# A change to a kernel

A Trainium2 kernel in raw Bass for eight cores. Each change is traced through the code before it is run; then its result is given, and at the end why.

## The inputs

From the reference program:

~~~python
kernel_name = 'mk_adj_ffn_d1_adj_r2_beff75'
_drawn_inputs = setup_inputs
def setup_inputs(seed: int=0):
    np.random.seed(seed)
    _w = jnp.asarray
    def _rec_inputs():
        import jax
        import jax.numpy as jnp
        _gk = jax.random.key(seed)
        x = -0.0002928 + 1 * jax.random.normal(jax.random.fold_in(_gk, 1), (4096, 256), jnp.float32)
        _a = jax.random.bernoulli(jax.random.fold_in(_gk, 2), 0.000488281, (4096, 4096))
        _a = jnp.logical_or(_a, jnp.swapaxes(_a, -1, -2))
        _a = jnp.logical_or(_a, jnp.eye(4096, dtype=bool))
        _af = _a.astype(jnp.float32)
        _af = _af * jax.random.uniform(jax.random.fold_in(_gk, 3), (4096, 4096), jnp.float32, 0.05, 5.41998)
        adj = _af
        return (x, adj)
    x, adj = _rec_inputs()
    def _L0_gnn_setup():
        import jax, jax.numpy as jnp
        import numpy as np
        N = 4096
        D = 256
        EPS = 1e-12
        key = jax.random.key(seed)
        k1, k2 = jax.random.split(key)
        cur = jax.random.normal(k1, (N, D), dtype=jnp.float32)
        incidence_m = jax.random.normal(k2, (N, N), dtype=jnp.float32)
        return {'cur': cur, 'incidence_m': incidence_m}
    _L0_gnn_all = _L0_gnn_setup()
    _L0_gnn_in = {k: v for k, v in _L0_gnn_all.items() if k in ()}
    del _L0_gnn_all
    def _L0_ffn_setup():
        import jax, jax.numpy as jnp
        import numpy as np
        MAX_THRESHOLD = 0.25
        B, S, D, E = (8, 2048, 256, 8)
        key = jax.random.key(seed)
        ks = jax.random.split(key, 5)
        scale = 1.0 / np.sqrt(D)
        return {'inputs': jax.random.normal(ks[0], (B, S, D), dtype=jnp.float32), 'W_gate': jax.random.normal(ks[1], (D, E), dtype=jnp.float32) * scale, 'b_gate': jnp.zeros((E,), dtype=jnp.float32), 'W_thr': jax.random.normal(ks[2], (D, 1), dtype=jnp.float32) * scale, 'b_thr': jnp.zeros((1,), dtype=jnp.float32), 'W_exp': jax.random.normal(ks[3], (E, D, D), dtype=jnp.float32) * scale, 'b_exp': jnp.zeros((E, D), dtype=jnp.float32)}
    _L0_ffn_all = _L0_ffn_setup()
    _L0_ffn_in = {k: v for k, v in _L0_ffn_all.items() if k in ('W_gate', 'b_gate', 'W_thr', 'b_thr', 'W_exp', 'b_exp')}
    del _L0_ffn_all
    return {'x': x, 'adj': adj, 'L0_ffn_W_gate': _L0_ffn_in['W_gate'], 'L0_ffn_b_gate': _L0_ffn_in['b_gate'], 'L0_ffn_W_thr': _L0_ffn_in['W_thr'], 'L0_ffn_b_thr': _L0_ffn_in['b_thr'], 'L0_ffn_W_exp': _L0_ffn_in['W_exp'], 'L0_ffn_b_exp': _L0_ffn_in['b_exp']}
def setup_inputs(seed=0):
    import zlib
    import numpy as np
    out = dict(_drawn_inputs(seed))
    spreads = {'L0_ffn_b_gate': (0.0, 0.1), 'L0_ffn_b_exp': (0.0, 0.1)}
    factors = {}
    for name, (base, spread) in spreads.items():
        noise = np.random.default_rng([zlib.crc32(name.encode()), seed]).standard_normal(out[name].shape)
        drawn = base * np.exp(spread * noise) if base else spread * noise
        out[name] = jnp.asarray(drawn.astype(out[name].dtype))
    for name, factor in factors.items():
        out[name] = (out[name] * factor).astype(out[name].dtype)
    return out
~~~

## The kernel

This version passes the check below. Parts that the changes do not touch are left out, as marked.

~~~python
from contextlib import ExitStack
import numpy as np
import concourse.bass as bass
import concourse.mybir as mybir
from concourse.bass_utils import run_bass_kernel_spmd
F32 = mybir.dt.float32
F32R = mybir.dt.float32r
BF16 = mybir.dt.bfloat16
ALU = mybir.AluOpType
ACT = mybir.ActivationFunctionType
AX = mybir.AxisListType
P = 128
CORES = 8
N = 4096
D = 256
E = 8
LN_EPS = 1e-5
NORM_EPS = 1e-12
MAX_THRESHOLD = 0.25
ROWS = N // CORES
G = ROWS // P
J = N // P
DH = D // P
ONES = 2
DX = D + ONES
NG = E + 1
NGP = NG + 1
PAIR = 2
PAIRS = E // PAIR
W_QUARTERS = 4
B_LOW = 32
B_ROWS = B_LOW + PAIRS
ROW_PAIR = 2
STAT = 3
SHARED = 3
JOINED = SHARED
CHUNK = 2
CHUNKS = J // CHUNK
WIDTH = CHUNK * SHARED * P
TILE = 1024
TILE_BLOCKS = TILE // P
TILES = J // TILE_BLOCKS
SIZE = [WIDTH] * CHUNKS + [TILE] * TILES
STEPS = len(SIZE)
FIRST_UNIT = [sum(SIZE[:s]) // P for s in range(STEPS + 1)]
RING = 24
ADJ_RING = 4
X_RING = 8
def place(s):
    first = FIRST_UNIT[s] % RING * P
    assert first + SIZE[s] <= RING * P
    return slice(first, first + SIZE[s])
def steps_over(s):
    return min(n for n in range(s + 1) if FIRST_UNIT[n] >= FIRST_UNIT[s + 1] - RING)
BATCHES = (tuple(range(SHARED)), (JOINED,))
EXPERTS = [(g, q) for batch in BATCHES for q in range(PAIRS) for g in batch]
LAST = len(EXPERTS) - 1
TILE_LOAD_AT = (1, 3, 5, 7)
OTHERS_LOAD_AT = 6
OWN_LOAD_AT = 10
W_LOAD_AT = (13, 15)
SIGNS_AT = (2, 4, 6, 7)
COUNT_JOINED_AT = 7
BOUND_JOINED_AT = 9
INVERSE_JOINED_AT = 11
DIAG_AT = 10
SPREAD_AT = 9
SCALE_MASK_AT = (11, 11, 13, 14)
JOIN_AT = (12, 12, 14, 15)
GATE_HIGH_AT = 8
GATE_LOW_AT = 8
B_HIGH_AT = 9
B_LOW_AT = 12
WARM_UP = 24
TURN_AT = (24, 28)
def build_program():
    nc = bass.Bass("TRN2", target_bir_lowering=False)
    x_all = nc.dram_tensor("x_all", [P, J // ROW_PAIR, D * ROW_PAIR], F32, kind="ExternalInput").ap()
    x_own = nc.dram_tensor("x_own", [P, G, D], F32, kind="ExternalInput").ap()
    adj_shared = nc.dram_tensor("adj_shared", [P, CHUNKS, WIDTH], F32, kind="ExternalInput").ap()
    adj_joined = nc.dram_tensor("adj_joined", [P, TILES, TILE], F32, kind="ExternalInput").ap()
    w_exp = nc.dram_tensor("w_exp", [P, DH, E * D], F32, kind="ExternalInput").ap()
    b_exp = nc.dram_tensor("b_exp", [PAIRS, PAIR * D], F32, kind="ExternalInput").ap()
    gate = nc.dram_tensor("gate", [P, DH, NG], F32, kind="ExternalInput").ap()
    gate_b = nc.dram_tensor("gate_b", [1, NG], F32, kind="ExternalInput").ap()
    out = nc.dram_tensor("out", [P, G, D], F32, kind="ExternalOutput").ap()
    with ExitStack() as ctx:
        def sb(name, shape, dt=F32):
            return ctx.enter_context(nc.sbuf_tensor(name, shape, dt))
        def sem(name):
            return ctx.enter_context(nc.semaphore(name))
# ... lines 92 to 95 left out
        xn_lo = sb("xn_lo", [P, J, D], F32R)
# ... lines 97 to 100 left out
        w_lo = sb("w_lo", [P, DH, E * D], F32R)
        scratch = sb("scratch", [P, J * P], BF16)
        idle_in = scratch[:, 0:512]
        signs = scratch
        mask_scaled = scratch[:, :].bitcast(F32)
        work = sb("work", [P, SHARED, D])
        b_in = work[:, :, :].rearrange("p g d -> p (g d)")[:, 0:PAIR * D]
        rows = b_in.rearrange("p (q i) -> p q i", q=PAIRS)
        b_parts = sb("b_parts", [P, PAIR * D], F32R)
        b_rows = sb("b_rows", [P, PAIRS, P], F32R)
        stats0 = sb("stats0", [P, J, STAT])
        rstd0 = sb("rstd0", [P, J])
        shift0 = sb("shift0", [P, J])
        ident = sb("ident", [P, P])
        ones = sb("ones", [P, P])
        ones_16 = sb("ones_16", [P, P], BF16)
# ... lines 117 to 120 left out
        x1 = sb("x1", [P, G, D])
# ... lines 122 to 140 left out
        minus_top = sb("minus_top", [P, G])
        expd = sb("expd", [P, G, NG])
        total = sb("total", [P, G])
        thr_bias = sb("thr_bias", [P, G])
        weight = sb("weight", [P, G, E])
        wsum = sb("wsum", [P, 3, G])
        weight_n = sb("weight_n", [P, G, E])
        bank = [ctx.enter_context(nc.psum_tensor(f"bank{k}", [P, 512], F32)) for k in range(8)]
        agg = [bank[0], bank[2], bank[4], bank[6]]
        agg_m = [bank[1], bank[3], bank[5]]
        idle_out = bank[7][:, :]
        sign_sum = bank[7][:, 0:ONES]
        inv_spread = bank[7][:, P:2 * P]
        turned = [bank[k][:, 0:D] for k in (7, 0, 1, 7)]
        gate_out = [bank[3][:, 0:SHARED * 2 * NGP], bank[7][:, D:D + 2 * NGP]]
        FFN_BANKS = (2, 4, 5, 0, 1, 3)
        LAST_BANK = 6
        x_landed = [sem(f"x_landed{k}") for k in range(CHUNKS)]
        adj_landed = [sem(f"adj_landed{s}") for s in range(STEPS)]
        w_landed = [sem(f"w_landed{q}") for q in range(W_QUARTERS)]
        own_landed = sem("own_landed")
        gate_landed = sem("gate_landed")
        gate_zeroed = sem("gate_zeroed")
        gate_b_landed = sem("gate_b_landed")
        b_landed = sem("b_landed")
# ... lines 166 to 183 left out
        joined = sem("joined")
        w_hi_ready = sem("w_hi_ready")
        w_lo_ready = sem("w_lo_ready")
        gate_hi_ready = sem("gate_hi_ready")
        gate_lo_ready = sem("gate_lo_ready")
        b_zeroed = sem("b_zeroed")
        rows_step = sem("rows_step")
        b_rows_ready = sem("b_rows_ready")
        b_hi_ready = sem("b_hi_ready")
        b_parts_ready = sem("b_parts_ready")
        bound_joined = sem("bound_joined")
        bounded = sem("bounded")
        inverse_joined = sem("inverse_joined")
        inverse_ready = sem("inverse_ready")
# ... lines 198 to 202 left out
        added = sem("added")
# ... lines 204 to 213 left out
        logits_ready = sem("logits_ready")
# ... lines 215 to 220 left out
        weights_ready = sem("weights_ready")
        experts_ready = sem("experts_ready")
        combined = sem("combined")
        CONSTS = 7
        DEV_STEPS = 4
        def blocks_of(k):
            return slice(k * CHUNK, (k + 1) * CHUNK)
        def arrived(s):
            return adj_in[:, s % ADJ_RING, :] if s < CHUNKS else adj_tile[:, s - CHUNKS, :]
        def x_landing(k):
            return x_in[:, k % X_RING, :]
        def x_chunk(k):
            return x_landing(k).rearrange("p (d t) -> p t d", t=ROW_PAIR)
        def groups_of(b):
            return slice(BATCHES[b][0], BATCHES[b][-1] + 1)
        def combined_by(n):
            return PAIR * (n + 1)
        def w_place(q):
            return x_in[:, 2 * q:2 * q + 2, :].rearrange("p k e -> p (k e)")
        def w_quarter(t, q):
            h, part = divmod(q, 2)
            return t[:, h, part * TILE:(part + 1) * TILE]
        block = ctx.enter_context(nc.Block())
        @block.sync
        def _(sp):
            def load_x(k):
                if k >= X_RING:
                    sp.wait_ge(xn_lo_ready, k - X_RING + 1)
                sp.dma_start(x_landing(k), x_all[:, k, :]).then_inc(x_landed[k], 16)
            def load_adj(k):
                if k >= ADJ_RING:
                    sp.wait_ge(adj_lo_ready, k - ADJ_RING + 1)
                    sp.wait_ge(mask_ready, k - ADJ_RING + 1)
                sp.dma_start(arrived(k), adj_shared[:, k, :]).then_inc(adj_landed[k], 16)
            def load_tile(i):
                sp.dma_start(arrived(CHUNKS + i), adj_joined[:, i, :]).then_inc(adj_landed[CHUNKS + i], 16)
            def load_w(q):
                sp.wait_ge(xn_lo_ready, CHUNKS - X_RING + 2 * q + 2)
                sp.dma_start(w_place(q), w_quarter(w_exp, q)).then_inc(w_landed[q], 16)
            load_x(0)
            for k in range(CHUNKS):
                if k + 1 < CHUNKS:
                    load_x(k + 1)
                load_adj(k)
                if k in TILE_LOAD_AT:
                    load_tile(TILE_LOAD_AT.index(k))
                if k in W_LOAD_AT:
                    load_w(W_LOAD_AT.index(k))
                if k == OTHERS_LOAD_AT:
                    sp.wait_ge(b_zeroed, 1)
                    for row in (0, B_LOW):
                        sp.dma_start(b_in[row:row + PAIRS, :], b_exp).then_inc(b_landed, 16)
                    sp.wait_ge(gate_zeroed, 1)
                    sp.dma_start(gate_raw[:, :, 0:NG], gate).then_inc(gate_landed, 16)
                    sp.dma_start(gate_bias[:, :], gate_b.to_broadcast([P, NG])).then_inc(gate_b_landed, 16)
                if k == OWN_LOAD_AT:
                    sp.dma_start(x1[:, :, :], x_own).then_inc(own_landed, 16)
            for q in range(len(W_LOAD_AT), W_QUARTERS):
                load_w(q)
            for g in range(G):
                sp.wait_ge(combined, combined_by(EXPERTS.index((g, PAIRS - 1))))
                sp.dma_start(out[:, g, :], x1[:, g, :]).then_inc(stored, 16)
            sp.wait_ge(stored, 16 * G)
        @block.gpsimd
        def _(pool):
            nc.gpsimd.memset(minus_half[:, :], -0.5).then_inc(const_step, 1)
            nc.gpsimd.memset(sign_bias[:, :], -2.0 ** -120).then_inc(const_step, 1)
            nc.gpsimd.memset(ones[:, :], 1.0).then_inc(const_step, 1)
            nc.gpsimd.memset(ones_16[:, :], 1.0).then_inc(const_step, 1)
            nc.gpsimd.memset(half_16[:, 0:ONES], 0.5).then_inc(const_step, 1)
            nc.gpsimd.memset(half_16[:, ONES:2 * ONES], N / 2 / P).then_inc(const_step, 1)
            nc.gpsimd.memset(xn_hi[:, :, D:DX].bitcast(F32), 1.0).then_inc(ones_ready, 1)
            nc.gpsimd.memset(ident[:, :], 0.0)
            nc.gpsimd.memset(gate_raw[:, :, :], 0.0).then_inc(gate_zeroed, 1)
            nc.gpsimd.memset(b_in, 0.0).then_inc(b_zeroed, 1)
            def deviations(k):
                b = blocks_of(k)
                done = DEV_STEPS * k
                pool.wait_ge(stats0_done, k + 1)
                nc.gpsimd.tensor_scalar(rstd0[:, b], stats0[:, b, 2], 1 / D, LN_EPS, ALU.mult, ALU.add).then_inc(dev0_step, 1)
                nc.gpsimd.tensor_scalar(shift0[:, b], stats0[:, b, 1], -1.0, 0.0, ALU.mult, ALU.add).then_inc(dev0_step, 1)
                pool.wait_ge(dev0_step, done + 2)
                nc.gpsimd.tensor_tensor(rstd0[:, b], rstd0[:, b], minus_half[:, b], ALU.pow).then_inc(dev0_step, 1)
                pool.wait_ge(dev0_step, done + 3)
                nc.gpsimd.tensor_tensor(shift0[:, b], shift0[:, b], rstd0[:, b], ALU.mult).then_inc(dev0_step, 1)
            def b_low():
                part = b_parts[B_LOW:B_ROWS, :]
                pool.wait_ge(b_hi_ready, 1)
                pool.wait_ge(dev0_step, DEV_STEPS * (B_LOW_AT + 1))
                nc.gpsimd.tensor_tensor(part, b_in[B_LOW:B_ROWS, :], part.bitcast(F32), ALU.subtract).then_inc(b_parts_ready, 1)
                pool.wait_ge(b_parts_ready, 1)
            def pick_rows():
                pool.wait_ge(b_parts_ready, 1)
                nc.gpsimd.memset(rows, 0.0).then_inc(rows_step, 1)
                for i, row in enumerate((0, B_LOW)):
                    pool.wait_ge(rows_step, i + 1)
                    nc.gpsimd.affine_select(out=rows, in_=rows, compare_op=ALU.not_equal, fill=1.0, base=-row,
                                            pattern=[[-1, PAIRS], [0, P]], channel_multiplier=1).then_inc(rows_step, 1)
            def inverse_norms(groups):
                return nc.gpsimd.tensor_tensor(inv_norm[:, groups], count_least[:, groups],
                                               minus_half[:, 0:groups.stop - groups.start], ALU.pow)
            def inverse_deviation(g):
                pool.wait_ge(var_ready, g + 1)
                nc.gpsimd.tensor_scalar(rstd[:, g:g + 1], mean_var[:, g, 1:2], LN_EPS, None, ALU.add).then_inc(eps_added, 1)
                pool.wait_ge(eps_added, g + 1)
                nc.gpsimd.tensor_tensor(rstd[:, g:g + 1], rstd[:, g:g + 1], minus_half[:, 0:1], ALU.pow).then_inc(rstd_ready, 1)
            for k in range(CHUNKS):
                deviations(k)
                if k == 4:
                    nc.gpsimd.affine_select(out=ident[:, :], in_=ident[:, :], compare_op=ALU.not_equal, fill=1.0, base=0,
                                            pattern=[[-1, P]], channel_multiplier=1).then_inc(const_step, 1)
                if k == INVERSE_JOINED_AT:
                    pool.wait_ge(bound_joined, 1)
                    inverse_norms(slice(JOINED, G)).then_inc(inverse_joined, 1)
                if k == B_LOW_AT:
                    b_low()
            pick_rows()
            pool.wait_ge(bounded, SHARED)
            inverse_norms(groups_of(0)).then_inc(inverse_ready, 1)
            for g in range(G):
                inverse_deviation(g)
        @block.scalar
        def _(act):
            def high(s):
                if s < CHUNKS:
                    act.wait_ge(adj_landed[s], 16)
                else:
                    act.wait_ge(joined, s - CHUNKS + 1)
                if steps_over(s):
                    act.wait_ge(step_done, steps_over(s))
                nc.scalar.activation(adj_hi[:, place(s)], arrived(s), ACT.Copy).then_inc(adj_hi_ready, 1)
            def normalise_x(k):
                act.wait_ge(dev0_step, DEV_STEPS * (k + 1))
                for t in range(CHUNK):
                    j = k * CHUNK + t
                    part = x_chunk(k)[:, t, :]
                    nc.scalar.activation(part, part, ACT.Identity, bias=shift0[:, j:j + 1], scale=rstd0[:, j:j + 1]
                                         ).then_inc(xn_ready, 1)
                act.wait_ge(xn_ready, (k + 1) * CHUNK)
                nc.scalar.activation(xn_hi[:, blocks_of(k), 0:D], x_chunk(k), ACT.Copy).then_inc(xn_hi_ready, 1)
            def signs_of(i):
                act.wait_ge(adj_landed[CHUNKS + i], 16)
                if i == 0:
                    act.wait_ge(step_done, 1)
                nc.scalar.activation(signs[:, i * TILE:(i + 1) * TILE], arrived(CHUNKS + i), ACT.Sign,
                                     bias=sign_bias[:, 0:1], scale=2.0 ** 100).then_inc(signs_ready, 1)
            def gate_high():
                act.wait_ge(gate_landed, 16)
                nc.scalar.activation(gate_hi, gate_raw[:, :, :], ACT.Copy).then_inc(gate_hi_ready, 1)
            def b_high():
                act.wait_ge(b_landed, 32)
                nc.scalar.activation(b_parts[:, :], b_in, ACT.Copy).then_inc(b_hi_ready, 1)
            def pair_rows():
                act.wait_ge(rows_step, 3)
                nc.scalar.activation(b_rows[:, :, :], rows, ACT.Copy).then_inc(b_rows_ready, 1)
            def w_high(q):
                act.wait_ge(w_landed[q], 16)
                nc.scalar.activation(w_quarter(w_hi, q), w_place(q), ACT.Copy).then_inc(w_hi_ready, 1)
            def turn_high(g):
                act.wait_ge(x2_turned, g + 1)
                nc.scalar.activation(x2_hi[:, g, :], turned[g], ACT.Copy).then_inc(x2_hi_ready, 1)
            def exponents(b):
                act.wait_ge(top_ready, b + 1)
                for g in BATCHES[b]:
                    nc.scalar.activation(expd[:, g, 0:E], logits[:, g, 0:E], ACT.Exp, bias=minus_top[:, g:g + 1],
                                         accum_out=total[:, g:g + 1])
                nc.scalar.activation(expd[:, groups_of(b), E:NG], logits[:, groups_of(b), E:NG], ACT.Tanh, scale=-0.5
                                     ).then_inc(exp_ready, 1)
            def choose(b):
                act.wait_ge(bias_ready, b + 1)
                for g in BATCHES[b]:
                    nc.scalar.activation(weight[:, g, :], expd[:, g, 0:E], ACT.Relu, bias=thr_bias[:, g:g + 1],
                                         scale=2 / MAX_THRESHOLD, accum_out=wsum[:, 0, g:g + 1]).then_inc(chosen, 1)
            act.wait_ge(const_step, 2)
            nc.scalar.activation(table_out[:, :], sign_bias[:, :], ACT.Exp)
            high(0)
            for k in range(CHUNKS):
                normalise_x(k)
                if k + 1 < CHUNKS:
                    high(k + 1)
# ... lines 401 to 403 left out
                    gate_high()
                if k == B_HIGH_AT:
                    b_high()
            w_high(0)
            w_high(1)
            high(CHUNKS)
            pair_rows()
            w_high(2)
            high(CHUNKS + 1)
            w_high(3)
            high(CHUNKS + 2)
            high(CHUNKS + 3)
            for g in BATCHES[0]:
                turn_high(g)
            exponents(0)
            choose(0)
            turn_high(JOINED)
            exponents(1)
            choose(1)
        @block.vector
        def _(dve):
            def statistics_x(k):
                dve.wait_ge(x_landed[k], 16)
                pair = stats0[:, blocks_of(k), :].rearrange("p t i -> p (t i)")
                nc.vector.bn_stats(pair, x_landing(k)).then_inc(stats0_done, 1)
            def low_x(k):
                dve.wait_ge(xn_hi_ready, k + 1)
                nc.vector.tensor_tensor(xn_lo[:, blocks_of(k), :], x_chunk(k), xn_hi[:, blocks_of(k), 0:D].bitcast(F32),
                                        ALU.subtract).then_inc(xn_lo_ready, 1)
            def masks(k):
                dve.wait_ge(adj_landed[k], 16)
                if steps_over(k):
                    dve.wait_ge(step_done, steps_over(k))
                nc.vector.tensor_scalar(mask[:, place(k)], arrived(k), 0.0, None, ALU.is_gt).then_inc(mask_ready, 1)
            def low(s):
                dve.wait_ge(adj_hi_ready, s + 1)
# ... lines 440 to 443 left out
            def bound_joined_count():
                dve.wait_ge(sign_sum_ready, 1)
                nc.vector.tensor_scalar(count_least[:, JOINED:G], sign_sum[:, 0:1], NORM_EPS ** 2, None, ALU.max
                                        ).then_inc(bound_joined, 1)
            def diagonal():
                dve.wait_ge(const_step, CONSTS)
                dve.wait_ge(inverse_joined, 1)
                nc.vector.tensor_scalar(inv_diag[:, :], ident[:, :], inv_norm[:, JOINED:G], None, ALU.mult
                                        ).then_inc(diag_ready, 1)
            def blocks(t):
                return t.rearrange("p (b r) -> p b r", r=P)
            def scaled(i):
                return mask_scaled[:, i % 2 * TILE:(i % 2 + 1) * TILE]
# ... lines 457 to 463 left out
            def join(i):
                dve.wait_ge(mask_scaled_ready, i + 1)
                nc.vector.tensor_tensor(arrived(CHUNKS + i), arrived(CHUNKS + i), scaled(i), ALU.add).then_inc(joined, 1)
            def w_low(q):
                dve.wait_ge(w_hi_ready, q + 1)
                nc.vector.tensor_tensor(w_quarter(w_lo, q), w_place(q), w_quarter(w_hi, q).bitcast(F32), ALU.subtract
                                        ).then_inc(w_lo_ready, 1)
            def gate_low():
                dve.wait_ge(gate_hi_ready, 1)
                nc.vector.tensor_tensor(gate_lo, gate_raw[:, :, :], gate_hi.bitcast(F32), ALU.subtract
                                        ).then_inc(gate_lo_ready, 1)
            def bound_counts():
                dve.wait_ge(step_done, CHUNKS)
                for g in BATCHES[0]:
                    nc.vector.tensor_scalar(count_least[:, g:g + 1], agg_m[g][:, D:D + 1], NORM_EPS ** 2, None, ALU.max
                                            ).then_inc(bounded, 1)
            def counts():
                for g in BATCHES[0]:
                    nc.vector.tensor_copy(count[:, g:g + 1], agg_m[g][:, D:D + 1]).then_inc(counted, 1)
# ... lines 483 to 495 left out
            def inverse_degree_joined():
                dve.wait_ge(step_done, STEPS)
                nc.vector.reciprocal(inv_degree[:, JOINED:G], agg[JOINED][:, D:D + 1]).then_inc(inv_degree_ready, 1)
# ... lines 499 to 503 left out
            def add_masked(g):
                dve.wait_ge(masked_scale_ready, 1)
                dve.wait_ge(added_first, g + 1)
                nc.vector.scalar_tensor_tensor(x1[:, g, :], agg_m[g][:, 0:D], masked_scale[:, g:g + 1], x1[:, g, :],
                                               ALU.mult, ALU.add).then_inc(added, 1)
            def add_joined():
                dve.wait_ge(inv_degree_ready, 2)
                nc.vector.scalar_tensor_tensor(x1[:, JOINED, :], agg[JOINED][:, 0:D], inv_degree[:, JOINED:G],
                                               x1[:, JOINED, :], ALU.mult, ALU.add).then_inc(added, 1)
            def statistics(g):
                dve.wait_ge(added, g + 1)
                nc.vector.bn_stats(stats[:, g, :], x1[:, g, :]).then_inc(stats_ready, 1)
            def variance(g):
                dve.wait_ge(stats_ready, g + 1)
                nc.vector.bn_aggr(mean_var[:, g, :], stats[:, g, :]).then_inc(var_ready, 1)
            def normalise(g):
                dve.wait_ge(rstd_ready, g + 1)
                if g == 0:
                    dve.wait_ge(b_rows_ready, 1)
                if g == JOINED:
                    dve.wait_ge(x2_turned, 1)
                nc.vector.tensor_scalar(work[:, g % SHARED, :], x1[:, g, :], mean_var[:, g, 0:1], rstd[:, g:g + 1],
                                        ALU.subtract, ALU.mult).then_inc(xn2_ready, 1)
            def turn_low(g):
                dve.wait_ge(x2_hi_ready, g + 1)
                nc.vector.tensor_tensor(x2_lo[:, g, :], turned[g], x2_hi[:, g, :].bitcast(F32), ALU.subtract
                                        ).then_inc(x2_lo_ready, 1)
            def top(b):
                groups, n = groups_of(b), len(BATCHES[b])
                if b == 0:
                    dve.wait_ge(gate_b_landed, 16)
                dve.wait_ge(gate_ready, b + 1)
                products = gate_out[b].rearrange("p (g e) -> p g e", g=n)
                nc.vector.tensor_tensor(logits_lo[:, groups, :], products[:, :, NGP:NGP + NG],
                                        gate_bias[:, :].unsqueeze(1).to_broadcast([P, n, NG]), ALU.add
                                        ).then_inc(logits_lo_ready, 1)
                dve.wait_ge(logits_lo_ready, b + 1)
                nc.vector.tensor_tensor(logits[:, groups, :], products[:, :, 0:NG], logits_lo[:, groups, :], ALU.add
                                        ).then_inc(logits_ready, 1)
                dve.wait_ge(logits_ready, b + 1)
                nc.vector.tensor_reduce(minus_top[:, groups], logits[:, groups, 0:E], AX.X, ALU.max, negate=True
                                        ).then_inc(top_ready, 1)
            def thresholds(b):
                groups = groups_of(b)
                dve.wait_ge(exp_ready, b + 1)
                nc.vector.scalar_tensor_tensor(thr_bias[:, groups], expd[:, groups, E], 1.0, total[:, groups],
                                               ALU.subtract, ALU.mult).then_inc(bias_ready, 1)
            def weights(b):
                groups = groups_of(b)
                dve.wait_ge(chosen, groups.stop)
                nc.vector.scalar_tensor_tensor(wsum[:, 1, groups], wsum[:, 0, groups], 0.0, wsum[:, 0, groups],
                                               ALU.is_equal, ALU.add).then_inc(guarded, 1)
                dve.wait_ge(guarded, b + 1)
                nc.vector.reciprocal(wsum[:, 2, groups], wsum[:, 1, groups]).then_inc(inv_wsum_ready, 1)
                dve.wait_ge(inv_wsum_ready, b + 1)
                for g in BATCHES[b]:
                    nc.vector.tensor_scalar(weight_n[:, g, :], weight[:, g, :], wsum[:, 2, g:g + 1], None, ALU.mult
                                            ).then_inc(weights_ready, 1)
            def combine(n):
                g, q = EXPERTS[n]
                dve.wait_ge(weights_ready, g + 1)
                for i in range(PAIR):
                    e = q * PAIR + i
                    products = bank[FFN_BANKS[n % len(FFN_BANKS)]][:, i * D:(i + 1) * D]
                    if n == LAST:
                        products = bank[LAST_BANK if i else FFN_BANKS[n % len(FFN_BANKS)]][:, 0:D]
                        dve.wait_ge(experts_ready, n + i + 1)
                    elif i == 0:
                        dve.wait_ge(experts_ready, n + 1)
                    if i:
                        dve.wait_ge(combined, PAIR * n + 1)
                    elif (g, q - 1) in EXPERTS:
                        dve.wait_ge(combined, combined_by(EXPERTS.index((g, q - 1))))
                    nc.vector.scalar_tensor_tensor(x1[:, g, :], products, weight_n[:, g, e:e + 1], x1[:, g, :],
                                                   ALU.mult, ALU.add).then_inc(combined, 1)
            nc.vector.memset(idle_in, 0.0).then_inc(idle_zeroed, 1)
            statistics_x(0)
            statistics_x(1)
            for k in range(CHUNKS):
                masks(k)
# ... lines 584 to 633 left out
            top(0)
            normalise(JOINED)
            thresholds(0)
            weights(0)
            combine(0)
            turn_low(JOINED)
            for n in range(1, 4):
                combine(n)
            top(1)
            combine(4)
            thresholds(1)
            combine(5)
            weights(1)
            for n in range(6, len(EXPERTS)):
                combine(n)
        @block.tensor
        def _(pe):
            def multiply_tile(s, j, at, g):
                a_hi, a_lo, m = (t[:, place(s).start + at:place(s).start + at + P] for t in (adj_hi, adj_lo, mask))
                x_hi, x_lo = xn_hi[:, j, :], xn_lo[:, j, :]
                start, stop = j == 0, j == J - 1
                nc.tensor.matmul(agg[g][:, 0:DX], a_hi, x_hi, start=start, stop=False)
                nc.tensor.matmul(agg[g][:, 0:D], a_hi, x_lo, start=False, stop=False)
                mm = nc.tensor.matmul(agg[g][:, 0:DX], a_lo, x_hi, start=False, stop=stop)
                if g != JOINED:
                    nc.tensor.matmul(agg_m[g][:, 0:DX], m, x_hi, start=start, stop=False)
                    mm = nc.tensor.matmul(agg_m[g][:, 0:D], m, x_lo, start=False, stop=stop)
                if at + P == SIZE[s]:
                    mm.then_inc(step_done, 1)
            def count_signs():
                pe.wait_ge(signs_ready, TILES)
# ... lines 665 to 669 left out
            def spread():
                pe.wait_ge(bound_joined, 1)
                pe.wait_ge(diag_ready, 1)
                nc.tensor.matmul(inv_spread, ones[:, :], inv_diag[:, :], start=True, stop=True).then_inc(spread_ready, 1)
            def turn(g):
                pe.wait_ge(xn2_ready, g + 1)
                if g == 0:
                    pe.wait_ge(joined, TILES)
                elif g == 1:
                    pe.wait_ge(added, 1)
                elif g == JOINED:
                    pe.wait_ge(x2_lo_ready, 1)
                for h in range(DH):
                    mm = nc.tensor.transpose(turned[g][:, h * P:(h + 1) * P], work[:, g % SHARED, h * P:(h + 1) * P], ident[:, :])
                mm.then_inc(x2_turned, 1)
            def gates(b):
                if b == 0:
                    pe.wait_ge(gate_lo_ready, 1)
                    pe.wait_ge(added, 2)
                pe.wait_ge(x2_lo_ready, groups_of(b).stop)
                for k, g in enumerate(BATCHES[b]):
                    at = k * 2 * NGP
                    for h in range(DH):
                        x_hi, x_lo = (t[:, g, h * P:(h + 1) * P] for t in (x2_hi, x2_lo))
                        nc.tensor.matmul(gate_out[b][:, at:at + 2 * NGP], x_hi, gate_parts[:, h, :], start=(h == 0), stop=False)
                        mm = nc.tensor.matmul(gate_out[b][:, at:at + NGP], x_lo, gate_hi[:, h, :],
                                              start=False, stop=(h == DH - 1))
                mm.then_inc(gate_ready, 1)
            def multiply(o, g, at):
                q, first = divmod(at.start, PAIR * D)
                nc.tensor.matmul(o, b_rows[:, q, :], b_parts[:, first:first + at.stop - at.start], start=True, stop=False)
                parts = [(a, w, h) for h in range(DH) for a, w in ((x2_lo, w_hi), (x2_hi, w_lo), (x2_hi, w_hi))]
                for i, (a, w, h) in enumerate(parts):
                    mm = nc.tensor.matmul(o, a[:, g, h * P:(h + 1) * P], w[:, h, at], start=False, stop=(i == len(parts) - 1))
                return mm
            def experts(n):
                g, q = EXPERTS[n]
                if n == 0:
                    pe.wait_ge(b_rows_ready, 1)
                    pe.wait_ge(b_parts_ready, 1)
                    pe.wait_ge(w_lo_ready, W_QUARTERS)
                    pe.wait_ge(added, SHARED)
                pe.wait_ge(x2_lo_ready, g + 1)
                ring = len(FFN_BANKS)
                o = bank[FFN_BANKS[n % ring]]
                if n >= ring:
                    pe.wait_ge(combined, combined_by(n - ring))
                elif o is bank[0]:
                    pe.wait_ge(x2_lo_ready, 2)
                elif o is bank[1]:
                    pe.wait_ge(x2_lo_ready, 3)
                elif o is bank[3]:
                    pe.wait_ge(logits_ready, 1)
                if n < LAST:
                    multiply(o[:, :], g, slice(q * PAIR * D, (q + 1) * PAIR * D)).then_inc(experts_ready, 1)
                    return
                e = q * PAIR
                multiply(o[:, 0:D], g, slice(e * D, (e + 1) * D)).then_inc(experts_ready, 1)
                pe.wait_ge(added, G)
                multiply(bank[LAST_BANK][:, 0:D], g, slice((e + 1) * D, (e + 2) * D)).then_inc(experts_ready, 1)
            pe.wait_ge(idle_zeroed, 1)
            for _ in range(WARM_UP):
                nc.tensor.matmul(idle_out, idle_in[:, 0:P], idle_in, start=True, stop=True)
            pe.wait_ge(ones_ready, 1)
            for k in range(CHUNKS):
                pe.wait_ge(mask_ready, k + 1)
                pe.wait_ge(adj_lo_ready, k + 1)
                pe.wait_ge(xn_lo_ready, k + 1)
                for t in range(CHUNK):
                    for g in range(SHARED):
                        multiply_tile(k, k * CHUNK + t, (t * SHARED + g) * P, g)
                if k == COUNT_JOINED_AT:
                    pe.wait_ge(const_step, CONSTS - 1)
                    count_signs()
                if k == SPREAD_AT:
                    spread()
            for j in range(J):
# ... lines 747 to 750 left out
                if j in TURN_AT:
                    if j == TURN_AT[0]:
                        pe.wait_ge(const_step, CONSTS)
                    turn(TURN_AT.index(j))
            for g in range(len(TURN_AT), SHARED):
                turn(g)
            for n in range(len(EXPERTS)):
                experts(n)
                if n == 0:
                    gates(0)
                if n == 2:
                    turn(JOINED)
                if n == 4:
                    gates(1)
    return nc
def kernel(x, adj, L0_ffn_W_gate, L0_ffn_b_gate, L0_ffn_W_thr, L0_ffn_b_thr, L0_ffn_W_exp, L0_ffn_b_exp):
    x, adj = np.asarray(x), np.asarray(adj)
    w_exp = np.asarray(L0_ffn_W_exp)
    x_all = x.reshape(P, J // ROW_PAIR, ROW_PAIR, D).transpose(0, 1, 3, 2)
    x_all = np.ascontiguousarray(x_all.reshape(P, J // ROW_PAIR, D * ROW_PAIR))
    gate = np.concatenate([np.asarray(L0_ffn_W_gate), np.asarray(L0_ffn_W_thr)], axis=1)
    shared = {
        "x_all": x_all,
        "w_exp": np.ascontiguousarray(w_exp.reshape(E, DH, P, D).transpose(2, 1, 0, 3).reshape(P, DH, E * D)),
        "b_exp": np.asarray(L0_ffn_b_exp).reshape(PAIRS, PAIR * D),
        "gate": np.ascontiguousarray(gate.reshape(DH, P, NG).transpose(1, 0, 2)),
        "gate_b": np.concatenate([np.asarray(L0_ffn_b_gate), np.asarray(L0_ffn_b_thr)]).reshape(1, NG),
    }
    maps = []
    for core in range(CORES):
        own = slice(core * ROWS, (core + 1) * ROWS)
        turned = adj[own].reshape(P, G, P, J).transpose(2, 3, 1, 0)
        maps.append(shared | {
            "x_own": np.ascontiguousarray(x[own].reshape(P, G, D)),
            "adj_shared": np.ascontiguousarray(turned[:, :, :SHARED].reshape(P, CHUNKS, WIDTH)),
            "adj_joined": np.ascontiguousarray(turned[:, :, JOINED].reshape(P, TILES, TILE)),
        })
    results = run_bass_kernel_spmd(build_program(), maps, core_ids=list(range(CORES))).results
    return np.concatenate([r["out"].reshape(ROWS, D) for r in results])
~~~

## The check

Each version is built for the chip and then run in the instruction-level simulator with its race detector on. The run must end, and the outputs must be finite and agree with the reference within bounds. A version can fail by a data race, a semaphore race, a deadlock, NaN or inf, wrong values, a read of memory that it has not written, or a refusal by the build. The simulator fills memory that was never written with NaN and refuses most reads of bytes that still belong to an earlier tile.

## Change 1, to the kernel above

~~~diff
--- before.py
+++ after.py
@@ -28,8 +28,7 @@
 PAIR = 2
 PAIRS = E // PAIR
 W_QUARTERS = 4
-B_LOW = 32
-B_ROWS = B_LOW + PAIRS
+PART_ROWS = (0, 32, 64)
 ROW_PAIR = 2
 STAT = 3
 SHARED = 3
@@ -73,6 +72,7 @@
 B_LOW_AT = 12
 WARM_UP = 24
 TURN_AT = (24, 28)
+BIAS_AFTER = (1, 1, 1, 0)
 def build_program():
     nc = bass.Bass("TRN2", target_bir_lowering=False)
     x_all = nc.dram_tensor("x_all", [P, J // ROW_PAIR, D * ROW_PAIR], F32, kind="ExternalInput").ap()
@@ -80,7 +80,7 @@
     adj_shared = nc.dram_tensor("adj_shared", [P, CHUNKS, WIDTH], F32, kind="ExternalInput").ap()
     adj_joined = nc.dram_tensor("adj_joined", [P, TILES, TILE], F32, kind="ExternalInput").ap()
     w_exp = nc.dram_tensor("w_exp", [P, DH, E * D], F32, kind="ExternalInput").ap()
-    b_exp = nc.dram_tensor("b_exp", [PAIRS, PAIR * D], F32, kind="ExternalInput").ap()
+    b_exp = nc.dram_tensor("b_exp", [E, D], F32, kind="ExternalInput").ap()
     gate = nc.dram_tensor("gate", [P, DH, NG], F32, kind="ExternalInput").ap()
     gate_b = nc.dram_tensor("gate_b", [1, NG], F32, kind="ExternalInput").ap()
     out = nc.dram_tensor("out", [P, G, D], F32, kind="ExternalOutput").ap()
@@ -104,10 +104,8 @@
         signs = scratch
         mask_scaled = scratch[:, :].bitcast(F32)
         work = sb("work", [P, SHARED, D])
-        b_in = work[:, :, :].rearrange("p g d -> p (g d)")[:, 0:PAIR * D]
-        rows = b_in.rearrange("p (q i) -> p q i", q=PAIRS)
-        b_parts = sb("b_parts", [P, PAIR * D], F32R)
-        b_rows = sb("b_rows", [P, PAIRS, P], F32R)
+        b_in = work[:, 0, :]
+        b_parts = sb("b_parts", [P, D], F32R)
         stats0 = sb("stats0", [P, J, STAT])
         rstd0 = sb("rstd0", [P, J])
         shift0 = sb("shift0", [P, J])
@@ -144,7 +142,8 @@
         thr_bias = sb("thr_bias", [P, G])
         weight = sb("weight", [P, G, E])
         wsum = sb("wsum", [P, 3, G])
-        weight_n = sb("weight_n", [P, G, E])
+        weight_n = sb("weight_n", [P, G, P])
+        weight_turned = xn_lo[:, 0:G * P // D, :].rearrange("p j d -> p (j d)").rearrange("p (g i) -> p g i", i=P)
         bank = [ctx.enter_context(nc.psum_tensor(f"bank{k}", [P, 512], F32)) for k in range(8)]
         agg = [bank[0], bank[2], bank[4], bank[6]]
         agg_m = [bank[1], bank[3], bank[5]]
@@ -153,7 +152,9 @@
         inv_spread = bank[7][:, P:2 * P]
         turned = [bank[k][:, 0:D] for k in (7, 0, 1, 7)]
         gate_out = [bank[3][:, 0:SHARED * 2 * NGP], bank[7][:, D:D + 2 * NGP]]
-        FFN_BANKS = (2, 4, 5, 0, 1, 3)
+        weight_out = [bank[6][:, k * P:(k + 1) * P] for k in range(G)]
+        bias_out = [bank[k][:, at:at + D] for k, at in ((3, 0), (3, D), (7, 0), (7, D))]
+        FFN_BANKS = (2, 4, 5, 0, 1)
         LAST_BANK = 6
         x_landed = [sem(f"x_landed{k}") for k in range(CHUNKS)]
         adj_landed = [sem(f"adj_landed{s}") for s in range(STEPS)]
@@ -187,8 +188,12 @@
         gate_hi_ready = sem("gate_hi_ready")
         gate_lo_ready = sem("gate_lo_ready")
         b_zeroed = sem("b_zeroed")
-        rows_step = sem("rows_step")
-        b_rows_ready = sem("b_rows_ready")
+        weights_zeroed = sem("weights_zeroed")
+        weight_turned_once = sem("weight_turned_once")
+        weight_hi_ready = sem("weight_hi_ready")
+        weight_lo_ready = sem("weight_lo_ready")
+        bias_out_ready = sem("bias_out_ready")
+        bias_added = sem("bias_added")
         b_hi_ready = sem("b_hi_ready")
         b_parts_ready = sem("b_parts_ready")
         bound_joined = sem("bound_joined")
@@ -268,8 +273,8 @@
                     load_w(W_LOAD_AT.index(k))
                 if k == OTHERS_LOAD_AT:
                     sp.wait_ge(b_zeroed, 1)
-                    for row in (0, B_LOW):
-                        sp.dma_start(b_in[row:row + PAIRS, :], b_exp).then_inc(b_landed, 16)
+                    for row in PART_ROWS:
+                        sp.dma_start(b_in[row:row + E, :], b_exp).then_inc(b_landed, 16)
                     sp.wait_ge(gate_zeroed, 1)
                     sp.dma_start(gate_raw[:, :, 0:NG], gate).then_inc(gate_landed, 16)
                     sp.dma_start(gate_bias[:, :], gate_b.to_broadcast([P, NG])).then_inc(gate_b_landed, 16)
@@ -293,6 +298,7 @@
             nc.gpsimd.memset(ident[:, :], 0.0)
             nc.gpsimd.memset(gate_raw[:, :, :], 0.0).then_inc(gate_zeroed, 1)
             nc.gpsimd.memset(b_in, 0.0).then_inc(b_zeroed, 1)
+            nc.gpsimd.memset(weight_n[:, :, :], 0.0).then_inc(weights_zeroed, 1)
             def deviations(k):
                 b = blocks_of(k)
                 done = DEV_STEPS * k
@@ -304,18 +310,12 @@
                 pool.wait_ge(dev0_step, done + 3)
                 nc.gpsimd.tensor_tensor(shift0[:, b], shift0[:, b], rstd0[:, b], ALU.mult).then_inc(dev0_step, 1)
             def b_low():
-                part = b_parts[B_LOW:B_ROWS, :]
+                low_rows = slice(PART_ROWS[1], PART_ROWS[1] + E)
+                part = b_parts[low_rows, :]
                 pool.wait_ge(b_hi_ready, 1)
                 pool.wait_ge(dev0_step, DEV_STEPS * (B_LOW_AT + 1))
-                nc.gpsimd.tensor_tensor(part, b_in[B_LOW:B_ROWS, :], part.bitcast(F32), ALU.subtract).then_inc(b_parts_ready, 1)
+                nc.gpsimd.tensor_tensor(part, b_in[low_rows, :], part.bitcast(F32), ALU.subtract).then_inc(b_parts_ready, 1)
                 pool.wait_ge(b_parts_ready, 1)
-            def pick_rows():
-                pool.wait_ge(b_parts_ready, 1)
-                nc.gpsimd.memset(rows, 0.0).then_inc(rows_step, 1)
-                for i, row in enumerate((0, B_LOW)):
-                    pool.wait_ge(rows_step, i + 1)
-                    nc.gpsimd.affine_select(out=rows, in_=rows, compare_op=ALU.not_equal, fill=1.0, base=-row,
-                                            pattern=[[-1, PAIRS], [0, P]], channel_multiplier=1).then_inc(rows_step, 1)
             def inverse_norms(groups):
                 return nc.gpsimd.tensor_tensor(inv_norm[:, groups], count_least[:, groups],
                                                minus_half[:, 0:groups.stop - groups.start], ALU.pow)
@@ -334,7 +334,6 @@
                     inverse_norms(slice(JOINED, G)).then_inc(inverse_joined, 1)
                 if k == B_LOW_AT:
                     b_low()
-            pick_rows()
             pool.wait_ge(bounded, SHARED)
             inverse_norms(groups_of(0)).then_inc(inverse_ready, 1)
             for g in range(G):
@@ -368,11 +367,8 @@
                 act.wait_ge(gate_landed, 16)
                 nc.scalar.activation(gate_hi, gate_raw[:, :, :], ACT.Copy).then_inc(gate_hi_ready, 1)
             def b_high():
-                act.wait_ge(b_landed, 32)
+                act.wait_ge(b_landed, 16 * len(PART_ROWS))
                 nc.scalar.activation(b_parts[:, :], b_in, ACT.Copy).then_inc(b_hi_ready, 1)
-            def pair_rows():
-                act.wait_ge(rows_step, 3)
-                nc.scalar.activation(b_rows[:, :, :], rows, ACT.Copy).then_inc(b_rows_ready, 1)
             def w_high(q):
                 act.wait_ge(w_landed[q], 16)
                 nc.scalar.activation(w_quarter(w_hi, q), w_place(q), ACT.Copy).then_inc(w_hi_ready, 1)
@@ -391,6 +387,12 @@
                 for g in BATCHES[b]:
                     nc.scalar.activation(weight[:, g, :], expd[:, g, 0:E], ACT.Relu, bias=thr_bias[:, g:g + 1],
                                          scale=2 / MAX_THRESHOLD, accum_out=wsum[:, 0, g:g + 1]).then_inc(chosen, 1)
+            def weight_high(b):
+                act.wait_ge(weight_turned_once, groups_of(b).stop)
+                first, n = BATCHES[b][0], len(BATCHES[b])
+                nc.scalar.activation(weight_turned[:, groups_of(b), :],
+                                     bank[6][:, first * P:(first + n) * P].rearrange("p (g i) -> p g i", g=n), ACT.Copy
+                                     ).then_inc(weight_hi_ready, 1)
             act.wait_ge(const_step, 2)
             nc.scalar.activation(table_out[:, :], sign_bias[:, :], ACT.Exp)
             high(0)
@@ -407,7 +409,6 @@
             w_high(0)
             w_high(1)
             high(CHUNKS)
-            pair_rows()
             w_high(2)
             high(CHUNKS + 1)
             w_high(3)
@@ -418,8 +419,10 @@
             exponents(0)
             choose(0)
             turn_high(JOINED)
+            weight_high(0)
             exponents(1)
             choose(1)
+            weight_high(1)
         @block.vector
         def _(dve):
             def statistics_x(k):
@@ -519,7 +522,7 @@
             def normalise(g):
                 dve.wait_ge(rstd_ready, g + 1)
                 if g == 0:
-                    dve.wait_ge(b_rows_ready, 1)
+                    dve.wait_ge(b_parts_ready, 1)
                 if g == JOINED:
                     dve.wait_ge(x2_turned, 1)
                 nc.vector.tensor_scalar(work[:, g % SHARED, :], x1[:, g, :], mean_var[:, g, 0:1], rstd[:, g:g + 1],
@@ -556,9 +559,23 @@
                 dve.wait_ge(guarded, b + 1)
                 nc.vector.reciprocal(wsum[:, 2, groups], wsum[:, 1, groups]).then_inc(inv_wsum_ready, 1)
                 dve.wait_ge(inv_wsum_ready, b + 1)
+                if b == 0:
+                    dve.wait_ge(weights_zeroed, 1)
                 for g in BATCHES[b]:
-                    nc.vector.tensor_scalar(weight_n[:, g, :], weight[:, g, :], wsum[:, 2, g:g + 1], None, ALU.mult
-                                            ).then_inc(weights_ready, 1)
+                    copies = weight_n[:, g, 0:32 * len(PART_ROWS)].rearrange("p (c i) -> p c i", i=32)[:, :, 0:E]
+                    nc.vector.tensor_scalar(copies, weight[:, g, :].unsqueeze(1).to_broadcast([P, len(PART_ROWS), E]),
+                                            wsum[:, 2, g:g + 1], None, ALU.mult).then_inc(weights_ready, 1)
+            def weight_low(b):
+                dve.wait_ge(weight_hi_ready, b + 1)
+                low_rows = slice(PART_ROWS[2], PART_ROWS[2] + E)
+                first, n = BATCHES[b][0], len(BATCHES[b])
+                part = weight_turned[low_rows, groups_of(b), :]
+                nc.vector.tensor_tensor(part, bank[6][low_rows, first * P:(first + n) * P].rearrange("p (g i) -> p g i", g=n),
+                                        part.bitcast(F32), ALU.subtract).then_inc(weight_lo_ready, 1)
+            def add_bias(g):
+                dve.wait_ge(bias_out_ready, g + 1)
+                dve.wait_ge(combined, combined_by(EXPERTS.index((g, BIAS_AFTER[g]))))
+                nc.vector.tensor_tensor(x1[:, g, :], bias_out[g], x1[:, g, :], ALU.add).then_inc(bias_added, 1)
             def combine(n):
                 g, q = EXPERTS[n]
                 dve.wait_ge(weights_ready, g + 1)
@@ -574,6 +591,8 @@
                         dve.wait_ge(combined, PAIR * n + 1)
                     elif (g, q - 1) in EXPERTS:
                         dve.wait_ge(combined, combined_by(EXPERTS.index((g, q - 1))))
+                        if q == BIAS_AFTER[g] + 1:
+                            dve.wait_ge(bias_added, g + 1)
                     nc.vector.scalar_tensor_tensor(x1[:, g, :], products, weight_n[:, g, e:e + 1], x1[:, g, :],
                                                    ALU.mult, ALU.add).then_inc(combined, 1)
             nc.vector.memset(idle_in, 0.0).then_inc(idle_zeroed, 1)
@@ -637,15 +656,23 @@
             weights(0)
             combine(0)
             turn_low(JOINED)
-            for n in range(1, 4):
-                combine(n)
+            combine(1)
+            weight_low(0)
+            combine(2)
+            combine(3)
             top(1)
             combine(4)
             thresholds(1)
             combine(5)
             weights(1)
+            for g in BATCHES[0]:
+                add_bias(g)
             for n in range(6, len(EXPERTS)):
                 combine(n)
+                if n == 8:
+                    weight_low(1)
+                if n == EXPERTS.index((JOINED, BIAS_AFTER[JOINED])):
+                    add_bias(JOINED)
         @block.tensor
         def _(pe):
             def multiply_tile(s, j, at, g):
@@ -695,18 +722,31 @@
                         mm = nc.tensor.matmul(gate_out[b][:, at:at + NGP], x_lo, gate_hi[:, h, :],
                                               start=False, stop=(h == DH - 1))
                 mm.then_inc(gate_ready, 1)
+            def turn_weights(b):
+                pe.wait_ge(weights_ready, groups_of(b).stop)
+                if b == 0:
+                    pe.wait_ge(added, G)
+                else:
+                    pe.wait_ge(weight_lo_ready, b)
+                for g in BATCHES[b]:
+                    nc.tensor.transpose(weight_out[g], weight_n[:, g, :], ident[:, :]).then_inc(weight_turned_once, 1)
+            def biases(b):
+                pe.wait_ge(weight_lo_ready, b + 1)
+                pe.wait_ge(b_parts_ready, 1)
+                pe.wait_ge(logits_ready, 2)
+                if b == 1:
+                    pe.wait_ge(bias_added, SHARED)
+                for g in BATCHES[b]:
+                    nc.tensor.matmul(bias_out[g], weight_turned[:, g, :], b_parts[:, :], start=True, stop=True
+                                     ).then_inc(bias_out_ready, 1)
             def multiply(o, g, at):
-                q, first = divmod(at.start, PAIR * D)
-                nc.tensor.matmul(o, b_rows[:, q, :], b_parts[:, first:first + at.stop - at.start], start=True, stop=False)
                 parts = [(a, w, h) for h in range(DH) for a, w in ((x2_lo, w_hi), (x2_hi, w_lo), (x2_hi, w_hi))]
                 for i, (a, w, h) in enumerate(parts):
-                    mm = nc.tensor.matmul(o, a[:, g, h * P:(h + 1) * P], w[:, h, at], start=False, stop=(i == len(parts) - 1))
+                    mm = nc.tensor.matmul(o, a[:, g, h * P:(h + 1) * P], w[:, h, at], start=(i == 0), stop=(i == len(parts) - 1))
                 return mm
             def experts(n):
                 g, q = EXPERTS[n]
                 if n == 0:
-                    pe.wait_ge(b_rows_ready, 1)
-                    pe.wait_ge(b_parts_ready, 1)
                     pe.wait_ge(w_lo_ready, W_QUARTERS)
                     pe.wait_ge(added, SHARED)
                 pe.wait_ge(x2_lo_ready, g + 1)
@@ -718,14 +758,12 @@
                     pe.wait_ge(x2_lo_ready, 2)
                 elif o is bank[1]:
                     pe.wait_ge(x2_lo_ready, 3)
-                elif o is bank[3]:
-                    pe.wait_ge(logits_ready, 1)
                 if n < LAST:
                     multiply(o[:, :], g, slice(q * PAIR * D, (q + 1) * PAIR * D)).then_inc(experts_ready, 1)
                     return
                 e = q * PAIR
                 multiply(o[:, 0:D], g, slice(e * D, (e + 1) * D)).then_inc(experts_ready, 1)
-                pe.wait_ge(added, G)
+                pe.wait_ge(weight_lo_ready, len(BATCHES))
                 multiply(bank[LAST_BANK][:, 0:D], g, slice((e + 1) * D, (e + 2) * D)).then_inc(experts_ready, 1)
             pe.wait_ge(idle_zeroed, 1)
             for _ in range(WARM_UP):
@@ -761,7 +799,14 @@
                 if n == 2:
                     turn(JOINED)
                 if n == 4:
+                    turn_weights(0)
                     gates(1)
+                if n == 6:
+                    biases(0)
+                if n == 8:
+                    turn_weights(1)
+                if n == 10:
+                    biases(1)
     return nc
 def kernel(x, adj, L0_ffn_W_gate, L0_ffn_b_gate, L0_ffn_W_thr, L0_ffn_b_thr, L0_ffn_W_exp, L0_ffn_b_exp):
     x, adj = np.asarray(x), np.asarray(adj)
@@ -772,7 +817,7 @@
     shared = {
         "x_all": x_all,
         "w_exp": np.ascontiguousarray(w_exp.reshape(E, DH, P, D).transpose(2, 1, 0, 3).reshape(P, DH, E * D)),
-        "b_exp": np.asarray(L0_ffn_b_exp).reshape(PAIRS, PAIR * D),
+        "b_exp": np.asarray(L0_ffn_b_exp),
         "gate": np.ascontiguousarray(gate.reshape(DH, P, NG).transpose(1, 0, 2)),
         "gate_b": np.concatenate([np.asarray(L0_ffn_b_gate), np.asarray(L0_ffn_b_thr)]).reshape(1, NG),
     }
~~~

### Trace

1. The diff, in order.
- Constants: `PART_ROWS = (0, 32, 64)` replaces `B_LOW`; `BIAS_AFTER` is new.
- `b_exp` becomes [8, 256]; `b_in` shrinks to `work[:, 0, :]`; `b_parts` is [P, 256]; `b_rows` and `rows` go.
- `weight_n` becomes [P, 4, 128]; `weight_turned` aliases `xn_lo` blocks 0 and 1.
- `weight_out` is four 128-column parts of bank 6. `bias_out` is bank 3 left and right, then bank 7 left and right. `FFN_BANKS` loses bank 3.
- Six semaphores are added and two removed.
- SP issues three bias loads. Pool adds a memset and loses `pick_rows`.
- ACT loses `pair_rows` and gains `weight_high`. DVE changes `weights` and gains `weight_low` and `add_bias`.
- PE gains `turn_weights` and `biases`; `multiply` drops its bias matmul.

2. Space and shapes. `weight_n` grows from 128 to 2048 bytes per partition, `b_parts` falls by 1024 and `b_rows` frees 2048, so the total falls. `xn_lo[:, 0:2, :]` flattens to 512 elements, which is 4 x 128 for `weight_turned`.

3. Does the bias arithmetic hold? `b_high` copies all rows, so rows 0-7 and 64-71 of `b_parts` hold the high part. `b_low` overwrites 32-39 with the low part. Each `weight_n` group has weights at columns 0-7, 32-39 and 64-71 and zeros elsewhere. Turned, these are rows at the same numbers; `weight_low` replaces rows 64-71 by the low part. The K=128 product is w_hi*b_hi + w_hi*b_lo + w_lo*b_hi. The remaining rows are zero by `memset(b_in, 0.0)` and `memset(weight_n...)`. Values are right.

4. Are `b_in` and `work[:, 0, :]` reused safely? Three loads give 48, and `b_high` waits `16 * len(PART_ROWS)` = 48. `b_low` waits `b_hi_ready`. `normalise(0)` now waits `b_parts_ready` 1, which follows both readers. The second and third work groups no longer hold bias data.

5. `weight_turned` over `xn_lo`: `weight_high(0)` waits `weight_turned_once` 3. Those increments sit on transposes issued after every aggregation matmul, and the Trainium skill's TensorE page says matmuls complete in program order. The last readers are done. `weights(0)` waits `weights_zeroed`, closing the memset against the strided write.

6. Bank 6. `turn_weights(0)` waits `added` 4, so `add_joined` has read `agg[JOINED]`. It writes columns 0-383; `weight_high(0)` waits for all three transposes, and `weight_low(0)` waits `weight_hi_ready` 1. `turn_weights(1)` waits `weight_lo_ready` 1, so both readers have left. `weight_high(1)` waits 4 and `weight_low(1)` waits high 2. The last expert half waits `weight_lo_ready` 2. Bank 6 is guarded at every handover. `weight_low` has one PSUM and one SBUF input, both at partition 64, which is legal.

7. Does the new order deadlock? `EXPERTS` has n=0-2 for q=0, 3-5 for q=1, 6-8 for q=2, 9-11 for q=3, 12-15 for the joined group. With a ring of 5, experts 0-4 use banks 2, 4, 5, 0, 1 and wait on no combine.
- DVE stops at `weight_low(0)` after `combine(1)`. PE reaches `turn_weights(0)` after expert 4 with `weights_ready` 3 already given before `combine(0)`. ACT has only `turn_high(JOINED)` in front, fed by PE after expert 2. It advances.
- Middle: expert 5 needs `combined` 2, expert 6 needs 4. `biases(0)` needs `logits_ready` 2 from `top(1)`, whose gate matmuls came before expert 5. `add_bias(0..2)` needs combines 3, 4, 5, all issued earlier.
- Expert 8 needs combine 3. `turn_weights(1)` then feeds `weight_high(1)` and DVE's `weight_low(1)` after `combine(8)`.
- Last: `biases(1)` after expert 10 needs `bias_added` 3 and `weight_lo_ready` 2, both given. `add_bias(3)` follows `combine(12)`, and `combine(13)` waits `bias_added` 4. Expert 15 uses bank 2 and waits for combine 10. No cycle.

8. `x1` updates: `combine(6)` waits `bias_added` 1, `combine(7)` 2, `combine(8)` 3. Output stores wait for the q=3 combines, after these. Ordered.

9. Old users of banks 3 and 7 before `biases(0)`: `logits_ready` 2 means `top(0)` and `top(1)` have read both gate outputs. `gates(1)` had waited `x2_lo_ready` 4, so `turned[3]` was read by ACT and DVE. Free.

10. Within `biases(0)`: three matmuls, each with `start=True, stop=True` and its own `.then_inc(bias_out_ready, 1)`. g=0 writes `bank[3][:, 0:256]` and gives 1; g=1 writes `bank[3][:, 256:512]` and gives 2; g=2 writes bank 7 and gives 3. The second start in bank 3 clears bits and leaves g=0's data, so values survive. The question is the reader beside the writer. `add_bias(0)` runs `dve.wait_ge(bias_out_ready, 1)` and reads `bias_out[0]` in bank 3 over all 128 partitions. At value 1 the g=1 matmul into the same bank and the same quadrants may still be running.

11. Does another wait close it? `add_bias(0)` also waits for `combined` 8 from expert 3, which says nothing about g=1. Its place after `weights(1)` orders it behind `chosen` and `weights_ready`, and none of these comes from `biases(0)`. PE waits for nothing between g=0 and g=1. So the DVE read and the PE write are unordered. The Trainium skill's PSUM page says a TensorE write and a VectorE read on one bank and quadrant collide even at disjoint columns, and asks for guarding by bank.

12. The overlap is plausible in time: DVE can already be parked on value 1, so g=0's completion releases it while g=1 follows back to back. Elsewhere the bank is respected: `spread` waits `bound_joined` for disjoint columns of bank 7, and `biases(1)` waits `bias_added` 3 before bank 7 right, after `add_bias(2)` reads bank 7 left. `add_bias(1)` reads bank 3 while g=2 may write bank 7, which are different banks. Only the g=0/g=1 pair is open.

13. The parts of `degrees`, `inverse_degrees`, `low`, `scale_mask`, `add_first` and `count_signs` left out are not needed for this. Data, progress and space hold. The one fault is the bank 3 conflict between `add_bias(0)` and the second matmul of `biases(0)`, present in the dependency graph whatever the schedule. The expected outcome is a reported PSUM bank race.

Verdict before the run: it fails with a data race (chance of passing: 8 in 100).

### Result

The version failed with a data race.

~~~text
PsumBankConflict: PSUM bank conflict (core 0): DVE READ(bank3) and the earlier PE WRITE(bank3) both use PSUM bank 3, partitions 0-31, and nothing orders them: the earlier instruction is PE instruction #705 and engine DVE is only synchronized with PE instructions through #704.
Prior Instruction I-1684 :  PE Matmult out=[dt.float32@bank3_set+256:[[512, 128], [1, 256]]] in=[dt.float32r@b_parts_set:[[256, 128], [1, 256]], dt.float32r@xn_lo_set+128:[[8192, 128], [1, 128]]] start_tensor_calc=True stop_tensor_calc=True tile_size=(128, 128) tile_position=(0, 0)  update:S[bias_out_ready]++1
Current Instruction I-814 : DVE TensorTensor out=[dt.float32@x1_set:[[1024, 128], [1, 256]]] in=[dt.float32@bank3_set:[[512, 128], [1, 256]], dt.float32@x1_set:[[1024, 128], [1, 256]]] op=AluOpType.add  update:S[bias_added]++1
~~~

## Trying a fix

Steps 10 and 11 found this: PE #705 is group 1's product at `bank3_set+256`, while DVE's read of `bank3_set` in `add_bias(0)` follows only #704, group 0's product. The repair makes that read wait for `bias_out_ready` 2, which covers both writes of bank 3.

~~~diff
--- before.py
+++ after.py
@@ -574,5 +574,5 @@
                                         part.bitcast(F32), ALU.subtract).then_inc(weight_lo_ready, 1)
             def add_bias(g):
-                dve.wait_ge(bias_out_ready, g + 1)
+                dve.wait_ge(bias_out_ready, max(g + 1, 2))
                 dve.wait_ge(combined, combined_by(EXPERTS.index((g, BIAS_AFTER[g]))))
                 nc.vector.tensor_tensor(x1[:, g, :], bias_out[g], x1[:, g, :], ALU.add).then_inc(bias_added, 1)
~~~

With the count at 2, both bank 3 products are complete before `add_bias(0)` reads. Groups 1, 2 and 3 keep counts 2, 3 and 4. PE issues the second product without waiting for DVE, so no cycle appears, and the later increments follow on the same engine. Bank 7 is already guarded by `bias_added` 3, and the bank 6 handovers recount cleanly. The remaining risk is a fault after this read that the first error hid. Chance of passing: 91 in 100.

The patched version passed the check.

The pass confirms the wait of 2: `add_bias(0)` reads once both products in bank 3 are complete. It cures the fault, adds no order beyond that, and gives up only the overlap of that read with the group 1 product. Moving `bias_out[1]` to another bank is possible too: `biases(0)` waits for `weight_lo_ready` 1, so the readers of bank 6 have left by then. `turn_weights(1)`, which writes bank 6 next, would then have to wait for `bias_added` 2. The patched version was not run on a chip.

## Why change 1 failed

The rule that decides the case is in the Trainium skill's PSUM page: a TensorE write and a VectorE read may not meet in one bank and quadrant, disjoint columns included. Before the change, bank 3 held one expert product with one increment, and its next writer waited for `combined`.

A chip would be exposed too: when the two accesses overlap, the page records an error status and mostly wrong data in the colliding read. This kernel on a chip: not run.

The trace in hindsight. The verdict was right. Step 10 found the pair and step 11 decided it, by showing that no other wait covers the second product. One side remark is inexact: step 4 says "The second and third work groups no longer hold bias data", but the old `b_in` took `0:PAIR * D`, 512 columns, so only groups 0 and 1 held it; the third never did. The patched version differs from the failing one only in this wait, so its pass bears out the trace's findings on bias values, bank 6 handovers and progress as far as the simulator checks them.

To carry over. When a change packs two groups' PSUM outputs into one bank and the same quadrants with an increment per matmul, check every later matmul into that bank against the first group's reader on another engine: either the reader waits for that matmul, or that matmul waits for the reader. Disjoint columns do not separate them.
